# Causal latent attention with grouped heads, residual and layer norm

A Trainium2 kernel in raw Bass, and a series of changes to it. Each change is traced through the code, then its result is given.

The kernel runs four batches, each as two windows (one per key/value group) of twelve causal tiles over two query chunks of 512; the first and last batch are unrolled and the middle ones are a loop on every engine. PE issues score units into `st_ps`, row-maximum units into `mx_ps`, value products into `u_ps`, and a numbered series of uses of the shared bank `sh_ps` (transposes, projections, row sums, outputs). ACT takes the exponentials into the slots of `pr`, DVE the maxima, divisions, residuals and norms, Pool the diagonal masks and the additions of odd tiles to even ones, and SP the stacking copies and the stores. Order between engines comes from counting semaphores: fill n of `sh_ps` waits for `sh_read` to reach n, and its reader waits for `sh_full` to reach n + 20, because 19 startup fills come first.

## The inputs

The reference program's inputs, by name, type and shape:

~~~text
L0_attn_x: float32 [4, 1024, 256]
L0_attn_wq: float32 [256, 1024]
L0_attn_wk_down: float32 [256, 64]
L0_attn_wv_down: float32 [256, 64]
L0_attn_wk_up: float32 [32, 128]
L0_attn_wv_up: float32 [32, 128]
L0_attn_wo: float32 [1024, 256]
L0_ffn_attn_mask: bool [1024, 1024]
L0_ffn_Wg: float32 [256, 16]
L0_ffn_Wq: float32 [16, 256, 64]
L0_ffn_bq: float32 [16, 64]
L0_ffn_Wkv: float32 [16, 256, 128]
L0_ffn_bkv: float32 [16, 128]
L0_ffn_Wo: float32 [16, 64, 256]
L0_ffn_bo: float32 [256]
L0_ffn_ln_g: float32 [256]
L0_ffn_ln_b: float32 [256]
~~~

## The kernel

This version passes the check below. Parts that the changes do not touch are left out, as marked.

~~~python
from contextlib import ExitStack
import concourse.bass as bass
from concourse import mybir
B, T, D = 4, 1024, 256
NH, NKV, DH, DL = 8, 2, 128, 32
HG = NH // NKV
P = 128
TT = T // P
CH = 512
NC = T // CH
CT = CH // P
ND = D // P
KS = 3 * DL
KM = KS + 2
EPS = 1e-5
SCALE = DH ** -0.5
MASKED = -(2.0 ** 126)
TILES = [(c, kt) for c in range(NC) for kt in range(CT * (c + 1))]
NE = len(TILES)
def first_query(c, kt):
    return max(0, kt - CT * c) * P
def st_units():
    out = []
    for e, (c, kt) in enumerate(TILES):
        per = max(1, CH // (CH - first_query(c, kt)))
        per = 4 if per >= 4 else per
        out += [(e, h, per) for h in range(0, HG, per)]
    return out
ST = st_units()
NST = len(ST)
ST_END = [1 + max(n for n, u in enumerate(ST) if u[0] == e) for e in range(NE)]
def mx_units():
    out = []
    for t in range(TT):
        w = (t % CT + 1) * P
        per = HG if HG * w <= 2 * CH else 2
        out += [(t, h, per, 1, w) for h in range(0, HG, per)]
        if t >= CT:
            out += [(t, h, 2, 0, CH) for h in range(0, HG, 2)]
    return out
MX = mx_units()
NMX = len(MX)
MX_C0 = sum(u[0] < CT for u in MX)
MX_AT = [1, 2, 2, 2, 1, 1, 2, 2, 2, 1, 3, 1]
MX_FROM = [sum(MX_AT[:e]) for e in range(NE)]
assert sum(MX_AT) == NMX and NMX % 2 == 0 and NST % 2 == 0 and NE == 12
USES_START = ["wqT0", "wqT1", "wqT2", "wqT3", "upT", "wq", "xT0", "xT1", "k0", "qa0", "xT2", "xT3",
              "k1", "qa1", "wo", "v", "qb0", "qb1", "m0"]
SETUP = USES_START.index("xT0")
FIRST, MID, LAST = 0, 1, 2
WINDOW0 = [[], ["m1", "sum1"], ["xT0", "sT1"], ["xT1", "rT1"], ["xT2", "f2"], ["f3", "xT3"], ["m0", "sum0"],
           ["k0", "sT0"], ["qa0", "rT0"], ["k1"], ["qa1"], []]
WINDOW1 = [[], ["m1", "sum1"], ["sT1"], ["rT1", "qb0"], ["qb1"], ["v"], ["m0", "sum0"],
           ["sT0"], ["rT0"], ["f0"], ["f1"], []]
def without(window, *names):
    return [[u for u in uses if u not in names] for uses in window]
USES_AT = {
    FIRST: [without(WINDOW0, "sum1", "sT1", "rT1", "f2", "f3"), WINDOW1],
    MID: [WINDOW0, WINDOW1],
    LAST: [without(WINDOW0, "xT0", "xT1", "xT2", "xT3", "k0", "k1", "qa0", "qa1"),
           without(WINDOW1, "qb0", "qb1", "v", "m0")],
}
USES_END = ["sum1", "sT1", "rT1", "f2", "f3"]
NORM1_AT = [(e, part) for e in range(4) for part in (0, 2)]
ADD_AT = {9: 6, 11: 8}
APPLY_AT = [8, 11]
def program(nc, x_d, wq_d, wkd_d, wvd_d, wku_d, wvu_d, wo_d, lng_d, lnb_d, out_d):
    F, R, BF = mybir.dt.float32, mybir.dt.float32r, mybir.dt.bfloat16
    ACT, ALU, AX = mybir.ActivationFunctionType, mybir.AluOpType, mybir.AxisListType
    with ExitStack() as ctx:
        def sb(name, shape, dtype=F):
            return ctx.enter_context(nc.sbuf_tensor(name, shape, dtype))
        def ps(name, shape, dtype=F):
            return ctx.enter_context(nc.psum_tensor(name, shape, dtype))
        def sem(name):
            return ctx.enter_context(nc.semaphore(name))
        ident = sb("ident", [P, P])
        identb = sb("identb", [P, P], BF)
        maskb = sb("maskb", [P, P], BF)
        ones = sb("ones", [P, DL])
        minus_half = sb("minus_half", [P, B * TT])
# ... lines 82 to 152 left out
        u_ready = sem("u_ready")
        v_ready = sem("v_ready")
        qstack_in = [[sem(f"qstack_in{g}{c}") for c in range(NC)] for g in range(NKV)]
        kstack_in = [[sem(f"kstack_in{g}{c}") for c in range(NC)] for g in range(NKV)]
        quad_done = sem("quad_done")
        ln_step = sem("ln_step")
        var_ready = sem("var_ready")
        rstd_ready = sem("rstd_ready")
        xn_ready = sem("xn_ready")
        x1_ready = sem("x1_ready")
        x1b_ready = sem("x1b_ready")
        y_ready = sem("y_ready")
        out_done = sem("out_done")
        carrier = sem("carrier")
        def flat(table):
            return [name for e in range(NE) for name in table[e]]
        def wait_apart(eng, *waits):
            for s, v in waits:
                eng.wait_ge(s, v)
                eng.sem_inc(carrier, 1)
        PV_AHEAD, PAIRS_AHEAD, U_AHEAD, Y_AHEAD = 3, 2, 1, 1
        def pv_count(w, tiles):
            return w * NE + (PV_AHEAD + tiles)
        def pair_count(w, pairs):
            return w * (NE // 2) + (PAIRS_AHEAD + pairs)
        def u_count(w, chunks):
            return w * NC + (U_AHEAD + chunks)
        def y_count(b, chunks):
            return b * NC + (Y_AHEAD + chunks)
        def uses_of(kind):
            return sum(len(flat(USES_AT[kind][g])) for g in range(NKV))
        def uses_before(b):
            if isinstance(b, int) and b == 0:
                return 0
            return (b - 1) * uses_of(MID) + uses_of(FIRST)
        def start_bank(name):
            return start_ps[USES_START.index(name) % len(start_ps)]
        def start_sem(name):
            return start_read[USES_START.index(name) % len(start_ps)]
        def start_full(name):
            return USES_START.index(name) + 1
        def wait_start(eng, name):
            eng.wait_ge(start_sem(name), USES_START.index(name) // len(start_ps) + 1)
        def sh_fills(n):
            return n + (len(USES_START) + 1)
        def use_no(b, g, kind, name):
            before = len(flat(USES_AT[kind][0])) if g else 0
            return uses_before(b) + (before + flat(USES_AT[kind][g]).index(name))
        USES_ALL = uses_before(B - 1) + uses_of(LAST)
        def sum0_before(b, g, kind):
            if g:
                return use_no(b, 0, kind, "sum0")
            names = flat(USES_AT[MID][1])
            return uses_before(b) - (len(names) - names.index("sum0"))
        block = ctx.enter_context(nc.Block())
        @block.sync
        def _(sp):
# ... lines 210 to 216 left out
            for b in range(1, B):
                sp.dma_start(x[:, b, :, :], x_d[b].rearrange("(t p) d -> p t d", p=P)).then_inc(x_in, 16)
            sp.dma_start(lng[:, :], lng_d[None, :].to_broadcast([P, D])).then_inc(ln_in, 16)
            sp.dma_start(lnb[:, :], lnb_d[None, :].to_broadcast([P, D])).then_inc(ln_in, 16)
            def stack_q(g, c):
                s = slice(c * CH, (c + 1) * CH)
                for piece, src in enumerate((q_hi, q_hi, q_lo)):
                    sp.dma_start(qs[g][piece * DL:(piece + 1) * DL, c, :, :].bitcast(F), src[:, s].bitcast(F)
                                 ).then_inc(qstack_in[g][c], 16)
            def stack_k(g, c):
                s = slice(c * CH, (c + 1) * CH)
                for piece, src in enumerate((k_hi, k_lo, k_hi)):
                    sp.dma_start(ks[g][piece * DL:(piece + 1) * DL, s].bitcast(F),
                                 src[g * DL:(g + 1) * DL, s].bitcast(F)).then_inc(kstack_in[g][c], 16)
            wait_start(sp, "k0")
            stack_k(0, 0)
            wait_start(sp, "qa0")
            stack_q(0, 0)
            wait_start(sp, "k1")
            stack_k(0, 1)
            wait_start(sp, "qa1")
            stack_q(0, 1)
            stack_k(1, 0)
            stack_k(1, 1)
            wait_start(sp, "qb0")
            stack_q(1, 0)
            wait_start(sp, "qb1")
            stack_q(1, 1)
            def batch(b, kind):
                w = b * 2
                if kind != FIRST:
                    put(b - 1, 1)
                wait_apart(sp, (st_full, w * NST + ST_END[7]),
                           (sh_read, use_no(b, 0, kind, "k0") + 1))
                stack_k(0, 0)
                wait_apart(sp, (sh_read, use_no(b, 0, kind, "qa0") + 1))
                stack_q(0, 0)
                wait_apart(sp, (st_full, w * NST + NST),
                           (sh_read, use_no(b, 0, kind, "k1") + 1))
                stack_k(0, 1)
                wait_apart(sp, (sh_read, use_no(b, 0, kind, "qa1") + 1))
                stack_q(0, 1)
                wait_apart(sp, (st_full, w * NST + (NST + ST_END[3])),
                           (sh_read, use_no(b, 1, kind, "qb0") + 1))
                stack_q(1, 0)
                wait_apart(sp, (st_full, w * NST + (NST + ST_END[7])))
                stack_k(1, 0)
                put(b, 0)
                wait_apart(sp, (st_full, w * NST + 2 * NST))
                stack_k(1, 1)
                wait_apart(sp, (sh_read, use_no(b, 1, kind, "qb1") + 1))
                stack_q(1, 1)
            def put(b, c):
                wait_apart(sp, (y_ready, y_count(b, c + 1)))
                sp.dma_start(out_d.rearrange("b (c t p) d -> b c p t d", c=NC, p=P)[b, c], y[:, :, :]
                             ).then_inc(out_done, 16)
            batch(0, FIRST)
            with sp.Fori(1, B - 1) as b:
                batch(b, MID)
# ... lines 276 to 280 left out
        def _(pe):
            def shared(n):
                if isinstance(n, int) and n == 0:
                    wait_start(pe, USES_START[(len(USES_START) - 1) // 4 * 4])
                else:
                    pe.wait_ge(sh_read, n)
            def starting(name):
                i = USES_START.index(name)
                if i >= len(start_ps):
                    wait_start(pe, USES_START[i - len(start_ps)])
            def st(w, g, n):
                e, h0, nh = ST[n]
                c, kt = TILES[e]
                off = first_query(c, kt)
                width = CH - off
                if n == 0 or ST[n - 1][0] != e:
                    if kt == 0:
                        pe.wait_ge(rows_in, w * 64 + 32 * (c + 1))
                if not (isinstance(w, int) and w == 0 and n < 2):
                    pe.wait_ge(exp_done, w * NST + (n - 1))
                nc.tensor.matmul(st_ps[n % 2][:, 0:nh * width], ks[g][0:KM, kt * P:(kt + 1) * P],
                                 qs[g][0:KM, c, h0:h0 + nh, off:CH], start=True, stop=True).then_inc(st_full, 1)
            def mx(w, bb, g, n):
                t, h0, nh, own, width = MX[n]
                if n == 0:
                    pe.wait_ge(qstack_in[g][0], (bb + 1) * 16 * 3)
                    pe.wait_ge(kstack_in[g][0], (bb + 1) * 16 * 3)
                if n == MX_C0:
                    pe.wait_ge(qstack_in[g][1], (bb + 1) * 16 * 3)
                    pe.wait_ge(kstack_in[g][1], (bb + 1) * 16 * 3)
                if not (isinstance(w, int) and w == 0 and n < 2):
                    pe.wait_ge(mx_free, w * NMX + (n - 1))
                pitch = 2 * CH // nh if width * nh > CH else width
                k0 = (t // CT) * CH if own else 0
                bank = mx_ps[n % 2]
                for i in range(nh):
                    last = nc.tensor.matmul(bank[:, i * pitch:i * pitch + width],
                                            qs[g][0:KS, t // CT, h0 + i, t % CT * P:(t % CT + 1) * P],
                                            ks[g][0:KS, k0:k0 + width], start=True, stop=not own)
                    if own:
                        last = nc.tensor.matmul(bank[:, i * pitch + width - P:i * pitch + width],
                                                identb[:, :], maskb[:, :], start=False, stop=True)
                last.then_inc(mx_full, 1)
            def pv(w, g, e):
                c, kt = TILES[e]
                off = first_query(c, kt)
                slot = e // 2 if e % 2 == 0 else 6 + (e // 2) % 2
                if e == 0:
                    pe.wait_ge(v_ready, w + 1)
                if kt == 0 and not (isinstance(w, int) and w == 0 and c == 0):
                    pe.wait_ge(u_read, u_count(w, c))
                if kt >= CT * c:
                    pe.wait_ge(diag_done, w * TT + (kt + 1))
                else:
                    pe.wait_ge(exp_done, w * NST + ST_END[e])
                for h in range(HG):
                    last = nc.tensor.matmul(u_ps[h * DL:(h + 1) * DL, off:CH], v[g][:, kt, :],
                                            pr[:, slot, h, off:CH], start=kt == 0, stop=kt == CT * (c + 1) - 1)
                last.then_inc(pv_done, 1)
            def sums(w, c):
                pairs = [e for e in range(0, NE, 2) if TILES[e][0] == c]
                if c:
                    pairs = [pairs[0], pairs[-1]]
                    pe.wait_ge(quad_done, w + 1)
                for e in pairs:
                    off = first_query(*TILES[e])
                    pe.wait_ge(pair_done, pair_count(w, e // 2 + 1))
                    for h in range(HG):
                        last = nc.tensor.matmul(sh_ps[h * DL:(h + 1) * DL, off:CH], ones[:, :],
                                                pr[:, e // 2, h, off:CH], start=e == pairs[0], stop=e == pairs[-1])
                return last
            def fill(name, n, w, wn, nb):
                bank = sh_ps
                if n is None:
                    starting(name)
                    bank = start_bank(name)
                else:
                    shared(n)
                c = int(name[-1]) if name[-1].isdigit() else 0
                kind = name.rstrip("0123456789")
                if kind == "xT":
                    pe.wait_ge(xn_ready, nb * TT + (1 if n is None else 2 * c - 5))
                    for i in range(2):
                        for d in range(ND):
# ... lines 365 to 367 left out
                elif kind == "k":
                    if n is None:
                        pe.wait_ge(weights_in, 4 * 16)
                        wait_start(pe, f"xT{2 * c}")
# ... lines 372 to 388 left out
                elif kind == "m":
                    pe.wait_ge(max_ready, wn * NC + 1 if c == 0 else w * NC + 2)
                    last = nc.tensor.transpose(bank[0:2 * HG * CT, 0:P],
                                               mx_split[:, :, :, :].rearrange("p a h t -> p (a h t)").bitcast(F),
# ... lines 393 to 440 left out
            for name in USES_START[SETUP:]:
                if name == "wo":
                    starting("wo")
                    pe.wait_ge(wo_loaded, 16)
                    for h in range(NH):
                        gg, j = h // HG, h % HG
                        last = nc.tensor.matmul(start_bank("wo")[j * DL:(j + 1) * DL, gg * D:(gg + 1) * D],
                                                upT[:, 1, :], wo_in[:, h, :], start=True, stop=True)
                    last.then_inc(sh_full, 1)
                    continue
                if name == "m0":
                    for i in range(MX_C0):
                        mx(0, 0, 0, i)
                fill(name, None, 0, 0, 0)
            for n in range(ST_END[0]):
                st(0, 0, n)
            for i in range(MX_C0, NMX):
                mx(0, 0, 0, i)
            def batch(b, kind):
                for g in range(NKV):
                    w = b * 2 + g
                    wn = b * 2 + (g + 1)
                    no_m = kind == LAST and g == 1
                    for e in range(NE):
                        units = list(range(ST_END[e - 1], ST_END[e])) if e else []
                        beside = [] if no_m else list(range(MX_FROM[e], MX_FROM[e] + MX_AT[e]))
                        names = list(USES_AT[kind][g][e])
                        for part in range(4):
                            if units:
                                st(w, g, units.pop(0))
                            if part == 1 and names:
                                name = names.pop(0)
                                fill(name, use_no(b, g, kind, name), w, wn, b + 1)
                            if part == 1 and e:
                                pv(w, g, e - 1)
                            if part != 1 and beside:
                                mx(wn, b + g, 1 - g, beside.pop(0))
                            if part == 3 and names:
                                name = names.pop(0)
                                fill(name, use_no(b, g, kind, name), w, wn, b + 1)
                    if not no_m:
                        for n in range(ST_END[0]):
                            st(wn, 1 - g, n)
                    pv(w, g, NE - 1)
            batch(0, FIRST)
            with pe.Fori(1, B - 1) as b:
                batch(b, MID)
            batch(B - 1, LAST)
            for i, name in enumerate(USES_END):
                fill(name, USES_ALL + i, 2 * B, 0, 0)
        @block.scalar
        def _(act):
            def exps(w, e, sum_before, between=None):
                c, kt = TILES[e]
                off = first_query(c, kt)
                width = CH - off
                slot = e // 2 if e % 2 == 0 else 6 + (e // 2) % 2
                first = isinstance(w, int) and w == 0
                if e % 2 == 0:
                    if not first:
                        act.wait_ge(sh_full, sh_fills(sum_before))
                elif not (first and e < 4):
                    act.wait_ge(pv_done, pv_count(w, e - 3))
                    act.wait_ge(pair_done, pair_count(w, e // 2 - 1))
                n0 = ST_END[e - 1] if e else 0
                for n in range(n0, ST_END[e]):
                    _, h0, nh = ST[n]
                    if n == n0 + 2 and between:
                        between()
                    act.wait_ge(st_full, w * NST + (n + 1))
                    nc.scalar.activation(pr[:, slot, h0:h0 + nh, off:CH],
                                         st_ps[n % 2][:, 0:nh * width].rearrange("p (h q) -> p h q", h=nh),
                                         ACT.Exp, scale=SCALE).then_inc(exp_done, 1)
            def copy_u(w, c):
                act.wait_ge(pv_done, pv_count(w, CT if c == 0 else NE))
                if not (isinstance(w, int) and w == 0 and c == 0):
                    act.wait_ge(u_ready, u_count(w, c))
                nc.scalar.activation(u_raw[:, :], u_ps[:, :], ACT.Copy).then_inc(u_read, 1)
            def read(name, n, w, g, nb):
                bank = sh_ps if n is not None else start_bank(name)
                done = sh_read if n is not None else start_sem(name)
                c = int(name[-1]) if name[-1].isdigit() else 0
                kind = name.rstrip("0123456789")
                if kind in ("sT", "rT", "f"):
                    return
                act.wait_ge(sh_full, start_full(name) if n is None else sh_fills(n))
                if kind == "xT":
                    dst = xnT[:, :, 2 * c * P:2 * (c + 1) * P].rearrange("p d (i q) -> p i d q", i=2)
                    nc.scalar.activation(dst, bank[:, :].rearrange("p (i d q) -> p i d q", i=2, d=ND), ACT.Copy
                                         ).then_inc(done, 1)
                elif kind == "k":
                    for gg in range(NKV):
                        if not (isinstance(nb, int) and nb == 0):
                            act.wait_ge(kstack_in[gg][c], nb * 16 * 3)
                    nc.scalar.activation(k_hi[:, c * CH:(c + 1) * CH], bank[0:NKV * DL, :], ACT.Copy
                                         ).then_inc(hi_ready, 1)
                elif kind in ("qa", "qb"):
                    if kind == "qb":
                        act.wait_ge(qstack_in[0][c], (nb + 1) * 16 * 3)
                    elif not (isinstance(nb, int) and nb == 0):
                        act.wait_ge(qstack_in[1][c], nb * 16 * 3)
                    nc.scalar.activation(q_hi[:, c * CH:(c + 1) * CH], bank[:, :], ACT.Copy
                                         ).then_inc(hi_ready, 1)
                elif kind == "sum":
                    nc.scalar.activation(s_raw[:, :], bank[:, :], ACT.Copy).then_inc(done, 1)
                elif kind == "v":
                    if not (isinstance(nb, int) and nb == 0):
                        act.wait_ge(v_ready, nb * 2)
                    nc.scalar.activation(v_both[:, :, :].rearrange("p t n -> p (t n)"), bank[:, :], ACT.Copy
                                         ).then_inc(done, 1)
                else:
                    wm, gm = (w + 1, 1 - g) if c == 0 else (w, g)
                    if not (isinstance(wm, int) and wm == 0 and c == 0):
                        act.wait_ge(rows_in, wm * 64 + 32 * c)
                    nc.scalar.activation(mx_row[:, :], bank[0:2 * HG * CT, 0:P], ACT.Copy).then_inc(done, 1)
                    if n is None:
                        wait_start(act, name)
                    else:
                        act.wait_ge(sh_read, n + 1)
                    for part in range(2):
                        act.dma_start(qs[gm][KS + part:KS + part + 1, c, :, :].rearrange("p h q -> p (h q)")
                                      .rearrange("p (r q) -> p r q", q=P).bitcast(F),
                                      mx_row[part * HG * CT:(part + 1) * HG * CT, :].bitcast(F)
                                      ).then_inc(rows_in, 16)
            def setup(name, dst, src):
                act.wait_ge(sh_full, start_full(name))
                nc.scalar.activation(dst, src, ACT.Copy).then_inc(start_sem(name), 1)
            for n in range(4):
                setup(f"wqT{n}", wqT[:, 2 * n:2 * n + 2, :].rearrange("p h n -> p (h n)"), start_bank(f"wqT{n}")[:, :])
            setup("upT", upT[:, :, :].rearrange("p a l -> p (a l)"), start_bank("upT")[:, 0:2 * DL])
            setup("wq", wqk[:, :, :].rearrange("p d (g l h) -> p (d g) h l", g=NKV, h=HG),
                  start_bank("wq")[:, :].rearrange("p (a h l) -> p a h l", h=HG, l=DL))
            for name in USES_START[SETUP:]:
                if name == "wo":
                    setup("wo", wvo[:, :, :].rearrange("p g n -> p (g n)"), start_bank("wo")[:, :])
                else:
                    read(name, None, -1, 1, 0)
            exps(0, 0, None)
            def batch(b, kind):
                for g in range(NKV):
                    w = b * 2 + g
                    no_before = kind == FIRST and g == 0
                    sums = [None if no_before else sum0_before(b, g, kind),
                            None if no_before else use_no(b, g, kind, "sum1")]
                    for e in range(NE):
                        names = list(USES_AT[kind][g][e])
                        def next_use():
                            if names:
                                name = names.pop(0)
                                read(name, use_no(b, g, kind, name), w, g, b + 1)
                        if e:
                            exps(w, e, sums[TILES[e][0]], next_use if ST_END[e] - ST_END[e - 1] > 2 else None)
                        if e == CT:
                            copy_u(w, 0)
                        next_use()
                        next_use()
                    if g == 0:
                        exps(b * 2 + 1, 0, use_no(b, 0, kind, "sum0"))
                    elif kind != LAST:
                        exps(b * 2 + 2, 0, use_no(b, 1, kind, "sum0"))
                    copy_u(w, 1)
            batch(0, FIRST)
            with act.Fori(1, B - 1) as b:
                batch(b, MID)
            batch(B - 1, LAST)
            read("sum1", USES_ALL, 0, 0, 0)
        @block.vector
        def _(dve):
            def maxima(w, n):
                t, h0, nh, own, width = MX[n]
                pitch = 2 * CH // nh if width * nh > CH else width
                dve.wait_ge(mx_full, w * NMX + (n + 1))
                nc.vector.tensor_reduce(mx_part[:, t // CT, own, h0:h0 + nh, t % CT],
                                        mx_ps[n % 2][:, 0:nh * pitch].rearrange("p (h k) -> p h k", h=nh)[:, :, 0:width],
                                        AX.X, ALU.max).then_inc(mx_free, 1)
            def split_max(w, c, uses_done):
                dve.wait_ge(mx_free, w * NMX + (NMX if c else MX_C0))
                if not (isinstance(uses_done, int) and uses_done == 0):
                    dve.wait_ge(sh_full, uses_done)
                m = mx_part[:, 0, 1, :, :]
                if c:
                    nc.vector.tensor_tensor(mx_all[:, :, :], mx_part[:, 1, 0, :, :], mx_part[:, 1, 1, :, :], ALU.max
                                            ).then_inc(mx_step, 1)
                    dve.wait_ge(mx_step, w * 3 + 2)
                    m = mx_all[:, :, :]
                nc.vector.tensor_scalar(mx_split[:, 0, :, :], m, -1.0, None, ALU.mult).then_inc(mx_step, 1)
                dve.wait_ge(mx_step, w * 3 + (3 if c else 1))
                nc.vector.scalar_tensor_tensor(out=mx_split[:, 1, :, :], in0=m, scalar=-1.0,
                                               in1=mx_split[:, 0, :, :].bitcast(F), op0=ALU.mult, op1=ALU.subtract
                                               ).then_inc(max_ready, 1)
            def norm1_stats(b0, b1, count):
# ... lines 632 to 638 left out
                        last = nc.vector.bn_aggr(mv1[:, b, t, :], st1[:, b, t, :])
                last.then_inc(ln_step, 1)
                dve.wait_ge(ln_step, 2 * count)
                nc.vector.tensor_scalar(var1[:, b0:b1, :], mv1[:, b0:b1, :, 1], EPS, None, ALU.add
                                        ).then_inc(var_ready, 1)
            def norm1_apply(bb, tiles):
                for t in tiles:
                    last = nc.vector.tensor_scalar(xn[:, t, :], x[:, bb, t, :], mv1[:, bb, t, 0:1],
                                                   rstd1[:, bb, t:t + 1], ALU.subtract, ALU.mult)
                last.then_inc(xn_ready, 1)
            def add_pair(w, e, h):
                if h == 0:
                    dve.wait_ge(pair_done, pair_count(w, e // 2 + 1))
                first = pr[:, CT // 2, h, :]
                last = nc.vector.tensor_tensor(first, first, pr[:, e // 2, h, :], ALU.add)
                if e == 8 and h == HG - 1:
                    last.then_inc(quad_done, 1)
            def reciprocals(n):
                dve.wait_ge(sh_full, sh_fills(n))
                nc.vector.reciprocal(r_q[:, :, :], sh_ps[:, :].rearrange("p (t h l) -> p t h l", t=CT, h=HG)[:, :, :, 0]
                                     ).then_inc(sh_read, 1)
                dve.wait_ge(sh_read, n + 1)
                nc.vector.tensor_copy(r_wide[:, :, :, :], r_q[:, :, :, None].to_broadcast([P, CT, HG, DL])
                                      ).then_inc(wide_ready, 1)
            def divide(w, g, c, n):
                dve.wait_ge(sh_full, sh_fills(n))
                dve.wait_ge(u_read, u_count(w, c + 1))
                nc.vector.tensor_tensor(uT[g][:, c * CH:(c + 1) * CH], sh_ps[:, :], u_raw[:, :], ALU.mult
                                        ).then_inc(sh_read, 1)
                dve.wait_ge(sh_read, n + 1)
                dve.sem_inc(u_ready, 1)
            def residual(b, j, n):
                dve.wait_ge(sh_full, sh_fills(n))
                two = x[:, b, 2 * j:2 * j + 2, :]
                nc.vector.tensor_tensor(two, sh_ps[:, :].rearrange("p (i d) -> p i d", i=2), two, ALU.add
                                        ).then_inc(sh_read, 1)
                wait_apart(dve, (sh_read, n + 1))
                for t in range(2 * j, 2 * j + 2):
                    last = nc.vector.bn_stats(st2[:, t % CT, :], x[:, b, t, :])
                if j % 2:
                    last.then_inc(ln_step, 1)
            def norm2_stats(steps):
                wait_apart(dve, (ln_step, steps + 1))
                for t in range(CT):
                    last = nc.vector.bn_aggr(mv2[:, t, :], st2[:, t, :])
                last.then_inc(ln_step, 1)
                dve.wait_ge(ln_step, steps + 2)
                nc.vector.tensor_scalar(var2[:, :], mv2[:, :, 1], 1.0 + EPS, EPS * EPS, ALU.mult, ALU.add
                                        ).then_inc(var_ready, 1)
            def norm2_apply(b, c, powers, steps, part):
                if part == 0:
                    dve.wait_ge(out_done, y_count(b, c) * 16)
                if part >= 2:
                    norm2_end(b, c, powers, steps, part)
                    return
                for t in range(2 * part, 2 * part + 2):
                    last = nc.vector.scalar_tensor_tensor(out=y[:, t, :], in0=x[:, b, c * CT + t, :], scalar=mv2[:, t, 0:1],
                                                          in1=lng[:, :], op0=ALU.subtract, op1=ALU.mult)
                if part == 1:
                    last.then_inc(ln_step, 1)
            def norm2_end(b, c, powers, steps, part):
                if part == 2:
                    dve.wait_ge(ln_step, steps + 3)
                    dve.wait_ge(rstd_ready, powers)
                    dve.wait_ge(x1b_ready, b * NC + (c + 1))
                for t in range(2 * part - 4, 2 * part - 2):
                    last = nc.vector.scalar_tensor_tensor(out=y[:, t, :], in0=y[:, t, :], scalar=rstd2[:, t:t + 1],
                                                          in1=x1b[:, t, :], op0=ALU.mult, op1=ALU.add)
                if part == 3:
                    last.then_inc(y_ready, 1)
            def low(name, n, nb):
# ... lines 710 to 713 left out
                done = sh_read if n is not None else start_sem(name)
                dve.wait_ge(sh_full, start_full(name) if n is None else sh_fills(n))
                dve.wait_ge(hi_ready, nb * len(order) + (order.index(name) + 1))
                s = slice(c * CH, (c + 1) * CH)
                if kind == "k":
# ... lines 719 to 742 left out
            for i in range(MX_C0, NMX):
                maxima(0, i)
            split_max(0, 1, start_full("m0"))
            dve.wait_ge(rstd_ready, 2)
            dve.wait_ge(ln_in, 2 * 16)
            def use(name, b, g, kind):
                n = use_no(b, g, kind, name)
                w = b * 2 + g
                if name[0] in "kq":
                    low(name, n, b + 1)
                if name[:2] == "sT":
                    reciprocals(n)
                if name == "rT0":
                    divide(w, g, 0, n)
                if name == "rT1":
                    divide(w - 1, 1 - g, 1, n)
                if name[0] == "f":
                    residual(b - int(name[1]) // 2, int(name[1]), n)
            def batch(b, kind):
                steps, powers = (4, 2) if kind == FIRST else (b * 6 + 1, b * 2 + 1)
                for g in range(NKV):
                    w = b * 2 + g
                    wn = b * 2 + (g + 1)
                    no_m = kind == LAST and g == 1
                    for e in range(NE):
                        units = [] if no_m else list(range(MX_FROM[e], MX_FROM[e] + MX_AT[e]))
                        names = list(USES_AT[kind][g][e])
                        for part in range(4):
                            if g == 0 and kind != LAST and (e, part) in NORM1_AT:
                                norm1_apply(b + 1, [NORM1_AT.index((e, part))])
                            if part == 1 and names:
                                use(names.pop(0), b, g, kind)
                            if part != 1 and units:
                                maxima(wn, units.pop(0))
                            if e in ADD_AT:
                                add_pair(w, ADD_AT[e], part)
                            if part == 3 and names:
                                use(names.pop(0), b, g, kind)
                            if e == APPLY_AT[g] and (g or kind != FIRST):
                                norm2_apply(b - 1 if g == 0 else b, 1 - g, powers + 1, steps, part)
                        if MX_FROM[e] < MX_C0 <= MX_FROM[e] + MX_AT[e] and not no_m:
                            split_max(wn, 0, sh_fills(use_no(b, g, kind, "m1")))
                        if e == NE - 1 and not no_m:
                            split_max(wn, 1, sh_fills(use_no(b, g, kind, "m0")))
                        if ("f3" if g == 0 else "f1") in USES_AT[kind][g][e]:
                            norm2_stats(steps)
                        if e == APPLY_AT[g] and (g or kind != FIRST):
                            steps, powers = steps + 3, powers + 1
                return steps, powers
            batch(0, FIRST)
            with dve.Fori(1, B - 1) as b:
                batch(b, MID)
            steps, powers = batch(B - 1, LAST)
            reciprocals(USES_ALL + 1)
            divide(2 * B - 1, 1, 1, USES_ALL + 2)
            residual(B - 1, 2, USES_ALL + 3)
            residual(B - 1, 3, USES_ALL + 4)
            norm2_stats(steps)
            for part in range(4):
                norm2_apply(B - 1, 1, powers + 1, steps, part)
        @block.gpsimd
        def _(pool):
# ... lines 805 to 816 left out
            def rsqrt(out, in_, n, count):
                pool.wait_ge(var_ready, count)
                nc.gpsimd.tensor_tensor(out, in_, minus_half[:, 0:n], ALU.pow).then_inc(rstd_ready, 1)
            def has_diagonal(e):
                return TILES[e][1] >= CT * TILES[e][0]
            def diagonal(w, e):
                c, kt = TILES[e]
                off = first_query(c, kt)
                slot = e // 2 if e % 2 == 0 else 6 + (e // 2) % 2
                wait_apart(pool, (exp_done, w * NST + ST_END[e]))
                blk = pr[:, slot, :, off:off + P]
                nc.gpsimd.affine_select(out=blk, in_=blk, compare_op=ALU.is_ge, fill=0.0, base=0,
                                        pattern=[[0, HG], [1, P]], channel_multiplier=-1).then_inc(diag_done, 1)
            def pair(w, e):
                c, kt = TILES[e]
                off = first_query(c, kt)
                pool.wait_ge(pv_done, pv_count(w, e))
                if kt >= CT * c:
                    pool.wait_ge(diag_done, w * TT + (kt + 1))
                else:
                    pool.wait_ge(exp_done, w * NST + ST_END[e])
                even = pr[:, e // 2, :, off:CH]
                nc.gpsimd.tensor_tensor(even, even, pr[:, 6 + (e // 2) % 2, :, off:CH], ALU.add).then_inc(pair_done, 1)
            def take_v(g):
                nc.gpsimd.tensor_copy(v[g][:, :, :], v_both[:, :, g * DL:(g + 1) * DL]).then_inc(v_ready, 1)
            def add_bias(b, c, reads):
                pool.wait_ge(sh_read, reads)
                pool.wait_ge(y_ready, y_count(b, c))
                nc.gpsimd.tensor_tensor(x1b[:, :, :], x[:, b, c * CT:(c + 1) * CT, :], lnb[:, None, :].to_broadcast([P, CT, D]), ALU.add
                                        ).then_inc(x1b_ready, 1)
# ... lines 847 to 855 left out
            def batch(b, kind):
                powers = 2 if kind == FIRST else b * 2 + 1
                for g in range(NKV):
# ... lines 859 to 874 left out
                    if g and kind != LAST:
                        wait_apart(pool, (pv_done, pv_count(w, NE)),
                                   (sh_read, use_no(b, 1, kind, "v") + 1))
                        take_v(0)
# ... lines 879 to 886 left out
def kernel(L0_attn_x, L0_attn_wq, L0_attn_wk_down, L0_attn_wv_down, L0_attn_wk_up, L0_attn_wv_up, L0_attn_wo,
# ... lines 888 to 896 left out
    for name, a in given.items():
        a = np.ascontiguousarray(a)
        arrays[f"in_{name}"] = a
        args.append(nc.dram_tensor(f"in_{name}", a.shape, mybir.dt.from_np(a.dtype), kind="ExternalInput").ap())
    out = nc.dram_tensor("out_y", (B, T, D), mybir.dt.float32, kind="ExternalOutput").ap()
# ... lines 902 to 905 left out
~~~

## The check

Each version is built for the chip and then run in the instruction-level simulator with its race detector on. The run must end, and the outputs must be finite and agree with the reference within bounds. A version can fail by a data race (a PSUM bank conflict among them), a semaphore race, a deadlock, NaN or inf, wrong values, a read of memory that it has not written, or a refusal by the build. The simulator fills memory that was never written with NaN and refuses most reads of bytes that still belong to an earlier tile.

## Change 1, to the kernel above

This one passes the check and is taken as given; later changes start from it.

~~~diff
--- before.py
+++ after.py
@@ -41,19 +41,19 @@
 MX = mx_units()
 NMX = len(MX)
 MX_C0 = sum(u[0] < CT for u in MX)
-MX_AT = [1, 2, 2, 2, 1, 1, 2, 2, 2, 1, 3, 1]
+MX_AT = [1, 1, 2, 1, 1, 2, 2, 2, 2, 1, 3, 2]
 MX_FROM = [sum(MX_AT[:e]) for e in range(NE)]
 assert sum(MX_AT) == NMX and NMX % 2 == 0 and NST % 2 == 0 and NE == 12
 USES_START = ["wqT0", "wqT1", "wqT2", "wqT3", "upT", "wq", "xT0", "xT1", "k0", "qa0", "xT2", "xT3",
               "k1", "qa1", "wo", "v", "qb0", "qb1", "m0"]
 SETUP = USES_START.index("xT0")
 FIRST, MID, LAST = 0, 1, 2
-WINDOW0 = [[], ["m1", "sum1"], ["xT0", "sT1"], ["xT1", "rT1"], ["xT2", "f2"], ["f3", "xT3"], ["m0", "sum0"],
-           ["k0", "sT0"], ["qa0", "rT0"], ["k1"], ["qa1"], []]
-WINDOW1 = [[], ["m1", "sum1"], ["sT1"], ["rT1", "qb0"], ["qb1"], ["v"], ["m0", "sum0"],
-           ["sT0"], ["rT0"], ["f0"], ["f1"], []]
+WINDOW0 = [["", ""], ["m1", "sum1"], ["sT1", "xT0"], ["rT1", "xT1"], ["f2", "xT2"], ["f3", "xT3"],
+           ["sum0", "m0"], ["sT0", ""], ["rT0", "k0"], ["", "qa0"], ["", "k1"], ["", "qa1"]]
+WINDOW1 = [["", ""], ["m1", "sum1"], ["sT1", ""], ["rT1", ""], ["", "v"], ["sum0", ""],
+           ["m0", "sT0"], ["", "rT0"], ["qb0", "f0"], ["", "f1"], ["qb1", ""], ["", ""]]
 def without(window, *names):
-    return [[u for u in uses if u not in names] for uses in window]
+    return [["" if u in names else u for u in uses] for uses in window]
 USES_AT = {
     FIRST: [without(WINDOW0, "sum1", "sT1", "rT1", "f2", "f3"), WINDOW1],
     MID: [WINDOW0, WINDOW1],
@@ -63,7 +63,7 @@
 USES_END = ["sum1", "sT1", "rT1", "f2", "f3"]
 NORM1_AT = [(e, part) for e in range(4) for part in (0, 2)]
 ADD_AT = {9: 6, 11: 8}
-APPLY_AT = [8, 11]
+APPLY_AT = [7, 11]
 def program(nc, x_d, wq_d, wkd_d, wvd_d, wku_d, wvu_d, wo_d, lng_d, lnb_d, out_d):
     F, R, BF = mybir.dt.float32, mybir.dt.float32r, mybir.dt.bfloat16
     ACT, ALU, AX = mybir.ActivationFunctionType, mybir.AluOpType, mybir.AxisListType
@@ -165,7 +165,7 @@
         out_done = sem("out_done")
         carrier = sem("carrier")
         def flat(table):
-            return [name for e in range(NE) for name in table[e]]
+            return [name for e in range(NE) for name in table[e] if name]
         def wait_apart(eng, *waits):
             for s, v in waits:
                 eng.wait_ge(s, v)
@@ -464,20 +464,18 @@
                     for e in range(NE):
                         units = list(range(ST_END[e - 1], ST_END[e])) if e else []
                         beside = [] if no_m else list(range(MX_FROM[e], MX_FROM[e] + MX_AT[e]))
-                        names = list(USES_AT[kind][g][e])
+                        names = USES_AT[kind][g][e]
                         for part in range(4):
                             if units:
                                 st(w, g, units.pop(0))
-                            if part == 1 and names:
-                                name = names.pop(0)
-                                fill(name, use_no(b, g, kind, name), w, wn, b + 1)
+                            if part == 1 and names[0]:
+                                fill(names[0], use_no(b, g, kind, names[0]), w, wn, b + 1)
                             if part == 1 and e:
                                 pv(w, g, e - 1)
                             if part != 1 and beside:
                                 mx(wn, b + g, 1 - g, beside.pop(0))
-                            if part == 3 and names:
-                                name = names.pop(0)
-                                fill(name, use_no(b, g, kind, name), w, wn, b + 1)
+                            if part == 3 and names[1]:
+                                fill(names[1], use_no(b, g, kind, names[1]), w, wn, b + 1)
                     if not no_m:
                         for n in range(ST_END[0]):
                             st(wn, 1 - g, n)
@@ -583,17 +581,18 @@
                     sums = [None if no_before else sum0_before(b, g, kind),
                             None if no_before else use_no(b, g, kind, "sum1")]
                     for e in range(NE):
-                        names = list(USES_AT[kind][g][e])
-                        def next_use():
-                            if names:
-                                name = names.pop(0)
+                        names = USES_AT[kind][g][e]
+                        def read_use(name):
+                            if name:
                                 read(name, use_no(b, g, kind, name), w, g, b + 1)
                         if e:
-                            exps(w, e, sums[TILES[e][0]], next_use if ST_END[e] - ST_END[e - 1] > 2 else None)
+                            many = ST_END[e] - ST_END[e - 1] > 2
+                            exps(w, e, sums[TILES[e][0]], (lambda: read_use(names[0])) if many else None)
+                            if not many:
+                                read_use(names[0])
                         if e == CT:
                             copy_u(w, 0)
-                        next_use()
-                        next_use()
+                        read_use(names[1])
                     if g == 0:
                         exps(b * 2 + 1, 0, use_no(b, 0, kind, "sum0"))
                     elif kind != LAST:
@@ -766,18 +765,18 @@
                     no_m = kind == LAST and g == 1
                     for e in range(NE):
                         units = [] if no_m else list(range(MX_FROM[e], MX_FROM[e] + MX_AT[e]))
-                        names = list(USES_AT[kind][g][e])
+                        names = USES_AT[kind][g][e]
                         for part in range(4):
                             if g == 0 and kind != LAST and (e, part) in NORM1_AT:
                                 norm1_apply(b + 1, [NORM1_AT.index((e, part))])
-                            if part == 1 and names:
-                                use(names.pop(0), b, g, kind)
+                            if part == 1 and names[0]:
+                                use(names[0], b, g, kind)
                             if part != 1 and units:
                                 maxima(wn, units.pop(0))
                             if e in ADD_AT:
                                 add_pair(w, ADD_AT[e], part)
-                            if part == 3 and names:
-                                use(names.pop(0), b, g, kind)
+                            if part == 3 and names[1]:
+                                use(names[1], b, g, kind)
                             if e == APPLY_AT[g] and (g or kind != FIRST):
                                 norm2_apply(b - 1 if g == 0 else b, 1 - g, powers + 1, steps, part)
                         if MX_FROM[e] < MX_C0 <= MX_FROM[e] + MX_AT[e] and not no_m:
~~~

## Change 2, on top of change 1

~~~diff
--- before.py
+++ after.py
@@ -41,7 +41,7 @@
 MX = mx_units()
 NMX = len(MX)
 MX_C0 = sum(u[0] < CT for u in MX)
-MX_AT = [1, 1, 2, 1, 1, 2, 2, 2, 2, 1, 3, 2]
+MX_AT = [1, 2, 2, 2, 1, 1, 2, 2, 2, 1, 3, 1]
 MX_FROM = [sum(MX_AT[:e]) for e in range(NE)]
 assert sum(MX_AT) == NMX and NMX % 2 == 0 and NST % 2 == 0 and NE == 12
 USES_START = ["wqT0", "wqT1", "wqT2", "wqT3", "upT", "wq", "xT0", "xT1", "k0", "qa0", "xT2", "xT3",
@@ -49,16 +49,16 @@
 SETUP = USES_START.index("xT0")
 FIRST, MID, LAST = 0, 1, 2
 WINDOW0 = [["", ""], ["m1", "sum1"], ["sT1", "xT0"], ["rT1", "xT1"], ["f2", "xT2"], ["f3", "xT3"],
-           ["sum0", "m0"], ["sT0", ""], ["rT0", "k0"], ["", "qa0"], ["", "k1"], ["", "qa1"]]
-WINDOW1 = [["", ""], ["m1", "sum1"], ["sT1", ""], ["rT1", ""], ["", "v"], ["sum0", ""],
+           ["sum0", "m0"], ["sT0", ""], ["rT0", "k0"], ["", "qa0"], ["", ""], ["", ""]]
+WINDOW1 = [["", ""], ["m1", "sum1"], ["sT1", "k1"], ["rT1", "qa1"], ["", "v"], ["sum0", ""],
            ["m0", "sT0"], ["", "rT0"], ["qb0", "f0"], ["", "f1"], ["qb1", ""], ["", ""]]
 def without(window, *names):
     return [["" if u in names else u for u in uses] for uses in window]
 USES_AT = {
     FIRST: [without(WINDOW0, "sum1", "sT1", "rT1", "f2", "f3"), WINDOW1],
     MID: [WINDOW0, WINDOW1],
-    LAST: [without(WINDOW0, "xT0", "xT1", "xT2", "xT3", "k0", "k1", "qa0", "qa1"),
-           without(WINDOW1, "qb0", "qb1", "v", "m0")],
+    LAST: [without(WINDOW0, "xT0", "xT1", "xT2", "xT3", "k0", "qa0"),
+           without(WINDOW1, "k1", "qa1", "qb0", "qb1", "v", "m0")],
 }
 USES_END = ["sum1", "sT1", "rT1", "f2", "f3"]
 NORM1_AT = [(e, part) for e in range(4) for part in (0, 2)]
@@ -252,9 +252,9 @@
                 wait_apart(sp, (sh_read, use_no(b, 0, kind, "qa0") + 1))
                 stack_q(0, 0)
                 wait_apart(sp, (st_full, w * NST + NST),
-                           (sh_read, use_no(b, 0, kind, "k1") + 1))
+                           (sh_read, use_no(b, 1, kind, "k1") + 1))
                 stack_k(0, 1)
-                wait_apart(sp, (sh_read, use_no(b, 0, kind, "qa1") + 1))
+                wait_apart(sp, (sh_read, use_no(b, 1, kind, "qa1") + 1))
                 stack_q(0, 1)
                 wait_apart(sp, (st_full, w * NST + (NST + ST_END[3])),
                            (sh_read, use_no(b, 1, kind, "qb0") + 1))
~~~

The change moves the uses `k1` and `qa1` from WINDOW0 to WINDOW1, points the SP waits at their new numbers, and sets another MX_AT. Two things are to be checked: whether `low` meets its names in the order that `hi_ready` counts, and whether the `kstack_in[0][1]` and `qstack_in[0][1]` counts that `mx` awaits at unit MX_C0 depend only on fills that PE issues earlier.

ACT raises `hi_ready` once for each `k`, `qa` and `qb` use, and `low` counts them by `order.index(name)`. By tile, the uses come as `k0`, `qa0` in WINDOW0 and `k1`, `qa1`, `qb0`, `qb1` in WINDOW1. That is the sequence of the version it starts from, so these counts hold.

`MX_FROM` begins 0, 1, 3, 5, so tile 3 takes unit 5 in part 0 and unit 6, which is MX_C0, in part 2. In the first batch's second window, `mx` has `bb` = 1 and group 0, so unit 6 waits for `qstack_in[0][1]` to reach 2 * 16 * 3 = 96. Startup supplied 48. The other 48 come from `stack_q(0, 1)` in SP's `batch`, after `sh_read` reaches `use_no(b, 1, kind, "qa1") + 1`. The first window has 11 uses, and `qa1` follows `m1`, `sum1`, `sT1`, `k1` and `rT1`: it is number 16, so SP needs 17.

`qa1` sits in slot 1 of tile 3, so PE fills it in part 3, behind unit 6. ACT's `read` and DVE's `low` need `sh_full` at 36, and 35 fills exist. PE waits for SP, SP for the readers, and they for PE.

Verdict: it deadlocks.

Result: the version deadlocked.

~~~text
DeadlockException: Deadlock detected!
simulate(): machine quiescent with 6 timeline(s) still parked — deadlock:
  Core 0: PE waits for SP, SP waits for ACT, ACT waits for PE.
  The program has branches, so an instruction said to be still to come may never run.
  Core 0: PE is stuck at I-898 (EventSemaphore, just before kernel.py:317): qstack_in01 (Sem130) is 48 and must be >= 96. SP I-115 (DMACopy, kernel.py:224) would add 16, but comes 1 instruction after I-114, where SP is stuck; 5 more instructions would add to it.
  Core 0: SP is stuck at I-114 (EventSemaphore, just before kernel.py:224): sh_read (Sem113) is 16 and must be >= 17. ACT I-2986 (Activation, kernel.py:547) would add 1, but comes 10 instructions after I-2970, where ACT is stuck; 64 more instructions would add to it.
[cut]
~~~

## Change 3, on top of change 1

~~~diff
--- before.py
+++ after.py
@@ -165,7 +165,7 @@
         out_done = sem("out_done")
         carrier = sem("carrier")
         def flat(table):
-            return [name for e in range(NE) for name in table[e] if name]
+            return [name for e in range(NE) for name in table[e]]
         def wait_apart(eng, *waits):
             for s, v in waits:
                 eng.wait_ge(s, v)
@@ -464,7 +464,7 @@
                     for e in range(NE):
                         units = list(range(ST_END[e - 1], ST_END[e])) if e else []
                         beside = [] if no_m else list(range(MX_FROM[e], MX_FROM[e] + MX_AT[e]))
-                        names = USES_AT[kind][g][e]
+                        names = list(USES_AT[kind][g][e])
                         for part in range(4):
                             if units:
                                 st(w, g, units.pop(0))
~~~

The change drops the filter on empty names from `flat`, and has PE take a list copy of each tile's pair of names. Two things are to be checked: whether the numbers from `use_no` and `uses_before` match the counts that `sh_full` and `sh_read` reach, and whether PE still issues the same fills in the same parts as ACT and DVE handle them.

`use_no` takes `flat(...).index(name)`, and `flat` now keeps the "" entries, so each window counts 24 places whatever it holds. In the first batch's first window, tile 0 gives two empty places and `m1` in tile 1 gets number 2. It is the first use that anything fills: all three engines skip "", so no fill or read ever stands for numbers 0 and 1.

PE's `fill` calls `shared(2)`, which is not the special case for 0, and waits for `sh_read` to reach 2. No use has been read, so it stands at 0. ACT, between the exponentials of tile 1, calls `read` for `m1` and waits for `sh_full` to reach `sh_fills(2)` = 2 + 20 = 22. The startup series made 19 fills. DVE's first use in this window is `sT0` in tile 7, and it needs a still higher `sh_full`.

The second place is harmless: PE only indexes `names[0]` and `names[1]`, so the copy changes no part or order. The numbers decide: PE cannot fill `m1` until uses are read, and ACT cannot read one until PE fills it.

Verdict: it deadlocks.

Result: the version deadlocked.

~~~text
DeadlockException: Deadlock detected!
simulate(): machine quiescent with 12 timeline(s) still parked — deadlock:
  Core 0: ACT waits for PE, PE waits for ACT.
  The program has branches, so an instruction said to be still to come may never run.
  Core 0: ACT is stuck at I-2824 (EventSemaphore, just before kernel.py:553): sh_full (Sem108) is 19 and must be >= 22. PE I-520 (Matmult, kernel.py:391) would add 1, but comes 1 instruction after I-519, where PE is stuck; 80 more instructions would add to it.
  Core 0: PE is stuck at I-519 (EventSemaphore, just before kernel.py:391): sh_read (Sem113) is 0 and must be >= 2. ACT I-2825 (Activation, kernel.py:553) would add 1, but comes 1 instruction after I-2824, where ACT is stuck; 80 more instructions would add to it.
[cut]
~~~

## Change 4, on top of change 1

~~~diff
--- before.py
+++ after.py
@@ -41,17 +41,17 @@
 MX = mx_units()
 NMX = len(MX)
 MX_C0 = sum(u[0] < CT for u in MX)
-MX_AT = [1, 1, 2, 1, 1, 2, 2, 2, 2, 1, 3, 2]
+MX_AT = [1, 1, 2, 1, 1, 2, 2, 2, 2, 2, 2, 2]
 MX_FROM = [sum(MX_AT[:e]) for e in range(NE)]
 assert sum(MX_AT) == NMX and NMX % 2 == 0 and NST % 2 == 0 and NE == 12
 USES_START = ["wqT0", "wqT1", "wqT2", "wqT3", "upT", "wq", "xT0", "xT1", "k0", "qa0", "xT2", "xT3",
               "k1", "qa1", "wo", "v", "qb0", "qb1", "m0"]
 SETUP = USES_START.index("xT0")
 FIRST, MID, LAST = 0, 1, 2
-WINDOW0 = [["", ""], ["m1", "sum1"], ["sT1", "xT0"], ["rT1", "xT1"], ["f2", "xT2"], ["f3", "xT3"],
-           ["sum0", "m0"], ["sT0", ""], ["rT0", "k0"], ["", "qa0"], ["", "k1"], ["", "qa1"]]
+WINDOW0 = [["", ""], ["m1", "sum1"], ["sT1", ""], ["rT1", "xT0"], ["f2", "xT1"], ["f3", "xT2"],
+           ["sum0", "xT3"], ["m0", "sT0"], ["", "rT0"], ["k0", "qa0"], ["", "k1"], ["", "qa1"]]
 WINDOW1 = [["", ""], ["m1", "sum1"], ["sT1", ""], ["rT1", ""], ["", "v"], ["sum0", ""],
-           ["m0", "sT0"], ["", "rT0"], ["qb0", "f0"], ["", "f1"], ["qb1", ""], ["", ""]]
+           ["m0", "sT0"], ["", "rT0"], ["qb0", "f0"], ["", "f1"], ["", "qb1"], ["", ""]]
 def without(window, *names):
     return [["" if u in names else u for u in uses] for uses in window]
 USES_AT = {
@@ -62,7 +62,7 @@
 }
 USES_END = ["sum1", "sT1", "rT1", "f2", "f3"]
 NORM1_AT = [(e, part) for e in range(4) for part in (0, 2)]
-ADD_AT = {9: 6, 11: 8}
+ADD_AT = {9: 6}
 APPLY_AT = [7, 11]
 def program(nc, x_d, wq_d, wkd_d, wvd_d, wku_d, wvu_d, wo_d, lng_d, lnb_d, out_d):
     F, R, BF = mybir.dt.float32, mybir.dt.float32r, mybir.dt.bfloat16
@@ -464,7 +464,7 @@
                     for e in range(NE):
                         units = list(range(ST_END[e - 1], ST_END[e])) if e else []
                         beside = [] if no_m else list(range(MX_FROM[e], MX_FROM[e] + MX_AT[e]))
-                        names = USES_AT[kind][g][e]
+                        names = list(USES_AT[kind][g][e])
                         for part in range(4):
                             if units:
                                 st(w, g, units.pop(0))
@@ -650,7 +650,7 @@
                     dve.wait_ge(pair_done, pair_count(w, e // 2 + 1))
                 first = pr[:, CT // 2, h, :]
                 last = nc.vector.tensor_tensor(first, first, pr[:, e // 2, h, :], ALU.add)
-                if e == 8 and h == HG - 1:
+                if e == max(ADD_AT.values()) and h == HG - 1:
                     last.then_inc(quad_done, 1)
             def reciprocals(n):
                 dve.wait_ge(sh_full, sh_fills(n))
~~~

The change shifts several uses in the windows, evens out MX_AT, and leaves only pair 6 in ADD_AT, with `quad_done` raised after the largest pair listed there. Two things are to be checked: whether `quad_done` rises once per window before `sums` waits for it, and whether every even-tile pair of the second chunk enters the row sums in `sh_ps` exactly once.

`add_pair` runs for parts 0 to 3 of tile 9 with pair 6. The condition `e == max(ADD_AT.values()) and h == HG - 1` is true at part 3, so `quad_done` rises once in every window, with no condition on batch or group. `sums` waits for `w + 1`, which that supplies. PE's list copy of the names changes no order.

The even tiles of the second chunk are 4, 6, 8 and 10, and Pool's `pair` adds tiles 5, 7, 9 and 11 to them. `add_pair` adds pair 6 into `pr[:, CT // 2, h, :]`, the slot of pair 4. `sums` still takes `pairs = [pairs[0], pairs[-1]]`, which is 4 and 10. In the version it starts from, pair 8 reached the sum through `ADD_AT` at tile 11. That entry is gone, and no printed line multiplies slot 4 by `ones`.

Pair 8 holds key tiles 4 and 5, keys 512 to 767. `pv` still adds their products to `u_ps`, but the denominator lacks their exponentials. For queries 512 to 1023 the reciprocal is therefore too large, and the error passes into the residual and the output.

Verdict: it gives wrong values.

Result: the version gave wrong values.

~~~text
output 0 (4, 1024, 256): relative error 2.114e-02 (under 2e-2 is asked for); farthest at (2, 771, 62): -0.695243775844574 for -0.2373127043247223
~~~

## Change 5, on top of change 1

~~~diff
--- before.py
+++ after.py
@@ -41,17 +41,17 @@
 MX = mx_units()
 NMX = len(MX)
 MX_C0 = sum(u[0] < CT for u in MX)
-MX_AT = [1, 1, 2, 1, 1, 2, 2, 2, 2, 1, 3, 2]
+MX_AT = [1, 1, 2, 1, 1, 2, 2, 2, 2, 2, 2, 2]
 MX_FROM = [sum(MX_AT[:e]) for e in range(NE)]
 assert sum(MX_AT) == NMX and NMX % 2 == 0 and NST % 2 == 0 and NE == 12
 USES_START = ["wqT0", "wqT1", "wqT2", "wqT3", "upT", "wq", "xT0", "xT1", "k0", "qa0", "xT2", "xT3",
               "k1", "qa1", "wo", "v", "qb0", "qb1", "m0"]
 SETUP = USES_START.index("xT0")
 FIRST, MID, LAST = 0, 1, 2
-WINDOW0 = [["", ""], ["m1", "sum1"], ["sT1", "xT0"], ["rT1", "xT1"], ["f2", "xT2"], ["f3", "xT3"],
-           ["sum0", "m0"], ["sT0", ""], ["rT0", "k0"], ["", "qa0"], ["", "k1"], ["", "qa1"]]
+WINDOW0 = [["", ""], ["m1", "sum1"], ["sT1", ""], ["rT1", "xT0"], ["f2", "xT1"], ["f3", "xT2"],
+           ["sum0", "xT3"], ["m0", "sT0"], ["", "rT0"], ["k0", "qa0"], ["", "k1"], ["", "qa1"]]
 WINDOW1 = [["", ""], ["m1", "sum1"], ["sT1", ""], ["rT1", ""], ["", "v"], ["sum0", ""],
-           ["m0", "sT0"], ["", "rT0"], ["qb0", "f0"], ["", "f1"], ["qb1", ""], ["", ""]]
+           ["m0", "sT0"], ["", "rT0"], ["qb0", "f0"], ["", "f1"], ["", "qb1"], ["", ""]]
 def without(window, *names):
     return [["" if u in names else u for u in uses] for uses in window]
 USES_AT = {
@@ -62,7 +62,7 @@
 }
 USES_END = ["sum1", "sT1", "rT1", "f2", "f3"]
 NORM1_AT = [(e, part) for e in range(4) for part in (0, 2)]
-ADD_AT = {9: 6, 11: 8}
+ADD_AT = {9: 6}
 APPLY_AT = [7, 11]
 def program(nc, x_d, wq_d, wkd_d, wvd_d, wku_d, wvu_d, wo_d, lng_d, lnb_d, out_d):
     F, R, BF = mybir.dt.float32, mybir.dt.float32r, mybir.dt.bfloat16
@@ -340,7 +340,7 @@
             def sums(w, c):
                 pairs = [e for e in range(0, NE, 2) if TILES[e][0] == c]
                 if c:
-                    pairs = [pairs[0], pairs[-1]]
+                    pairs = [e for e in pairs if e not in ADD_AT.values()]
                     pe.wait_ge(quad_done, w + 1)
                 for e in pairs:
                     off = first_query(*TILES[e])
@@ -650,7 +650,7 @@
                     dve.wait_ge(pair_done, pair_count(w, e // 2 + 1))
                 first = pr[:, CT // 2, h, :]
                 last = nc.vector.tensor_tensor(first, first, pr[:, e // 2, h, :], ALU.add)
-                if e == 8 and h == HG - 1:
+                if e == max(ADD_AT.values()) and h == HG - 1:
                     last.then_inc(quad_done, 1)
             def reciprocals(n):
                 dve.wait_ge(sh_full, sh_fills(n))
~~~

The change shifts several uses in the windows, leaves only pair 6 in ADD_AT, and lets `sums` multiply every second-chunk pair that ADD_AT does not list. Two things are to be checked: whether each second-chunk pair enters the row sums in `sh_ps` exactly once and complete, and whether the `pr` slots that `sums` reads stay intact until PE has read them.

The second chunk's even tiles are 4, 6, 8 and 10. With `ADD_AT = {9: 6}`, `sums` multiplies 4, 8 and 10 by `ones`, while `add_pair` puts pair 6 into slot 2, which is pair 4's. Each pair counts once. For each one `sums` waits for `pair_count(w, e // 2 + 1)`, so Pool has added the odd tile, and for `quad_done` at `w + 1`, raised after the fourth head of pair 6. Tile 4 has offset 0, so the `start` matmul covers all 512 columns before pair 8 and pair 10, which has offset 256, accumulate.

`sums` reads slots 2, 4 and 5. A window's second chunk is summed by the next window's `sum1` in tile 1, or by `USES_END` after the last window. The next writer is ACT: `exps` of every even tile from 4 on waits for `sh_full` at `sh_fills` of that `sum1`, so slot 4 was covered already. Pool's mask and addition follow that exponential.

The shifted uses keep their order among themselves. `m0` comes in tile 6 or 7, after `split_max` at the end of tile 4, and `k0` after `xT3`.

Verdict: it passes the check.

Result: the version passed the check.
